# A change to a kernel

A Trainium2 kernel in raw Bass. Each change is traced through the code before it is run; then its result is given, and at the end why.

## The inputs

The reference program's inputs, by name, type and shape:

~~~text
L0_attn_a_x: float32 [8, 256, 128]
L0_attn_a_Wq: float32 [128, 1024]
L0_attn_a_Wk: float32 [128, 1024]
L0_attn_a_Wv: float32 [128, 1024]
L0_attn_a_Wo: float32 [1024, 128]
L0_attn_a_bo: float32 [128]
L0_attn_b_W_in: float32 [772, 128]
L0_attn_b_conv_w: float32 [512, 4]
L0_attn_b_conv_b: float32 [512]
L0_attn_b_dt_bias: float32 [4]
L0_attn_b_A_log: float32 [4]
L0_attn_b_D: float32 [4]
L0_attn_b_norm_w: float32 [256]
L0_attn_b_W_out: float32 [128, 256]
L0_ffn_shared_w1: float32 [512, 128]
L0_ffn_shared_w2: float32 [128, 512]
L0_ffn_experts_w1: float32 [8, 512, 128]
L0_ffn_experts_w2: float32 [8, 128, 512]
L0_ffn_gate_w: float32 [8, 128]
~~~

## The kernel

This version passes the check below. Parts that the changes do not touch are left out, as marked.

~~~python
from contextlib import ExitStack
import numpy as np
import concourse.bass as bass
from concourse import mybir
from concourse.alu_op_type import AluOpType as ALU
F32 = mybir.dt.float32
BF16 = mybir.dt.bfloat16
I32 = mybir.dt.int32
U32 = mybir.dt.uint32
ACT = mybir.ActivationFunctionType
AX = mybir.AxisListType
P = 128
B, N, D = 8, 256, 128
T = B * N // P
TB = N // P
H, DH = 16, 64
PAIRS = H // 2
EPS = 1e-5
SCALE = DH ** -0.5
LARGE = 3.0e38
def phase_semaphore(nc, sems, name):
    sems.append(nc.alloc_semaphore(name))
    return sems[-1]
def end_phase(nc, sems):
# ... lines 25 to 54 stand in the diff
        def sem(name):
            return phase_semaphore(nc, sems, name)
        wq = sb("wq", [P, H * DH])
        wk = sb("wk", [P, H * DH])
        wv = sb("wv", [P, H * DH])
        wo = sb("wo", [P, PAIRS, D])
        bo = sb("bo", [P, D])
        ident = sb("ident", [P, P])
        rel_i = sb("rel_i", [P, QW], I32)
        rel = sb("rel", [P, QW])
        relm = sb("relm", [P, QW])
        bias = sb("bias", [P, H, QW])
        XB = sb("XB", [P, T, D])
        stats = sb("stats", [P, TB, 6])
        mv = sb("mv", [P, TB, 2])
        veps = sb("veps", [P, TB])
        half = sb("half", [P, TB])
        rstd = sb("rstd", [P, TB])
        xn = sb("xn", [P, TB, D])
        xT = sb("xT", [P, N])
        qT = sb("qT", [P, PAIRS, N])
        kT = sb("kT", [P, PAIRS, N])
        V = sb("V", [P, TB, H, DH + 1])
        S = sb("S", [P, 4, QW])
        low = sb("low", [P, 4, 2])
        E = sb("E", [P, 4, QW])
        ET = sb("ET", [P, 2, 2, QW])
        rden = sb("rden", [P, 2, 4])
        O = sb("O", [P, TB, H * DH])
        OT = sb("OT", [P, PAIRS, N])
# ... lines 85 to 97 stand in the diff
        bias_ok = sem("bias_ok")
        xb_ok = sem("xb_ok")
        mean_ok = sem("mean_ok")
        stat_ok = sem("stat_ok")
        var_ok = sem("var_ok")
        rstd_ok = sem("rstd_ok")
        xn_ok = sem("xn_ok")
        s_ok = sem("s_ok")
        low_ok = sem("low_ok")
        e_ok = sem("e_ok")
        et_ps = sem("et_ps")
        et_even = sem("et_even")
        et_odd = sem("et_odd")
# ... lines 111 to 140 stand in the diff
                sp.wait_ge(clear_ok, 1)
                for layer in range(LAYERS):
                    sp.dma_start(dram[f"slots{layer}"].rearrange("(t p) d -> p t d", p=P), clear[:, :, :])\
                      .then_inc(later_in, 16)
                sp.wait_ge(later_in, 16 * (len(w) + LAYERS))
            @block.gpsimd
            def _(pool):
                pool.dma_start(bo[:, :], dram["bo"].rearrange("(a d) -> a d", a=1).broadcast_to([P, D]))\
                    .then_inc(bo_in, 16)
                pool.memset(ident[:, :], 1.0).then_inc(consts, 1)
                pool.wait_ge(consts, 1)
# ... lines 152 to 154 left out
                pool.memset(V[:, :, :, DH:DH + 1], 1.0).then_inc(consts, 1)
                pool.iota(rel_i[:, 0:P], [[-1, P]], base=0, channel_multiplier=1).then_inc(consts, 1)
                pool.iota(rel_i[:, P:QW], [[-1, N]], base=P, channel_multiplier=1).then_inc(consts, 1)
                pool.wait_ge(consts, 6)
                pool.tensor_copy(rel[:, :], rel_i[:, :]).then_inc(consts, 1)
                pool.wait_ge(consts, 7)
                pool.affine_select(out=relm[:, 0:P], in_=rel[:, 0:P], compare_op=ALU.is_ge, fill=-1e33,
                                   base=0, pattern=[[-1, P]], channel_multiplier=1).then_inc(consts, 1)
                pool.affine_select(out=relm[:, P:QW], in_=rel[:, P:QW], compare_op=ALU.is_ge, fill=-1e33,
                                   base=P, pattern=[[-1, N]], channel_multiplier=1).then_inc(consts, 1)
                pool.wait_ge(consts, 9)
                root = np.float32((2.0 ** 8) ** (1.0 / H))
                slopes = (np.float32(1.0) / root ** np.arange(1, H + 1, dtype=np.float32)) / np.float32(SCALE)
# ... lines 168 to 179 stand in the diff
                pool.memset(clear[:, :, :], 0.0).then_inc(consts, 1)
# ... lines 181 to 194 stand in the diff
                        dve.bn_aggr(mv[:, t, :], stats[:, t, :]).then_inc(mean_ok, 1)
                    dve.wait_ge(mean_ok, b * 4 + 4)
# ... lines 197 to 219 stand in the diff
                            for h in (2 * p, 2 * p + 1):
                                dve.wait_ge(bias_ok, h + 1)
                                dve.wait_ge(s_ok, b * H + h + 1)
                                if h >= 4:
                                    dve.wait_ge(e_ok, b * H + h - 3)
                                dve.sem_inc(passed, 1)
                                sc = bank[2 * (p % 2) + h % 2]
                                for q, (c0, c1) in enumerate(((0, P), (P, QW))):
                                    last = dve.tensor_tensor_reduce(
                                        S[:, h % 4, c0:c1], sc[:, c0:c1], bias[:, h, c0:c1], -SCALE, LARGE,
                                        ALU.add, ALU.min, low[:, h % 4, q:q + 1])
                                last.then_inc(low_ok, 1)
                        elif step == "turn":
                            dve.wait_ge(et_ps, b * H + 2 * p + 2)
                            if p >= 2:
                                dve.wait_ge(o_ps, b * PAIRS + p - 1)
                            dve.tensor_copy(ET[:, p % 2, 1, :], turned[1][:, 0:QW]).then_inc(et_odd, 1)
                        elif step == "values":
                            dve.wait_ge(o_ps, b * PAIRS + p + 1)
                            ov = O_ps[:, 0:4 * (DH + 1)].rearrange("p (h t d) -> p t h d", h=2, t=TB)
                            dve.reciprocal(rden[:, p % 2, :].rearrange("p (t h) -> p t h", t=TB),
                                           ov[:, :, :, DH]).then_inc(rden_ok, 1)
                            dve.wait_ge(rden_ok, b * PAIRS + p + 1)
                            for t in range(TB):
                                last = dve.tensor_tensor(
                                    O[:, t, P * p:P * p + P].rearrange("p (h d) -> p h d", h=2),
                                    ov[:, t, :, 0:DH],
# ... lines 247 to 296 stand in the diff
                            for h in (2 * p, 2 * p + 1):
                                act.wait_ge(low_ok, b * H + h + 1)
                                if h >= 4:
                                    act.wait_ge(et_ps, b * H + h - 3)
                                for q, (c0, c1) in enumerate(((0, P), (P, QW))):
                                    last = act.activation(E[:, h % 4, c0:c1], S[:, h % 4, c0:c1], ACT.Exp,
                                                          bias=low[:, h % 4, q:q + 1], scale=-1.0)
                                last.then_inc(e_ok, 1)
                        elif step == "turn":
                            act.wait_ge(et_ps, b * H + 2 * p + 1)
                            if p >= 2:
                                act.wait_ge(o_ps, b * PAIRS + p - 1)
# ... lines 309 to 373 stand in the diff
                            pe.wait_ge(et_odd, b * PAIRS + p + 1)
                            for e in range(2):
                                h = 2 * p + e
                                for t in range(TB):
                                    c = (2 * e + t) * (DH + 1)
                                    for k in range(t + 1):
                                        last = pe.matmul(O_ps[:, c:c + DH + 1],
                                                         ET[:, p % 2, e, P * (t + k):P * (t + k) + P],
                                                         V[:, k, h, :], start=(k == 0), stop=(k == t))
# ... lines 383 to 405 stand in the diff
                                    last = pe.matmul(O_ps[:, D * t:D * t + D], OT[:, c, P * t:P * t + P],
# ... lines 407 to 421 stand in the diff
NSLOT = 2 * B * N // P + E_N - 1
LAYERS = 2
ROW = D + 2
RESULTS = 2 * T * P
def slot_steps(eng, step, end):
    for j in range(7):
        step(j, j)
    with eng.Fori(0, 7) as i:
        for u in range(7, 11):
            step(i * 4 + u, u)
    for j in range(35, end):
# ... lines 433 to 435 left out
def ffn_phase(nc, sems, dram, X, w, layer):
    GROUP = 4
    GROUPS = T // GROUP
    with ExitStack() as ctx:
        def sb(name, shape, dt=F32):
            return ctx.enter_context(nc.sbuf_tensor(f"f{layer}_{name}", shape, dt))
        def sem(name):
            return phase_semaphore(nc, sems, f"f{layer}_{name}")
        stats = sb("stats", [P, T, 6])
# ... lines 445 to 449 left out
        xT = sb("xT", [P, T * P])
# ... lines 451 to 479 left out
        after = sb("after", [1, NSLOT, E_N])
# ... lines 481 to 491 left out
        bank = [ctx.enter_context(nc.psum_tensor(f"f{layer}_bank{i}", [P, 512], F32)) for i in range(8)]
# ... lines 493 to 496 left out
        xn_ok = sem("xn_ok")
        copied = sem("copied")
        xT_ps = sem("xT_ps")
        xT_ok = sem("xT_ok")
# ... lines 501 to 521 left out
        y_ps = sem("y_ps")
# ... lines 523 to 527 left out
        slots, results = dram[f"slots{layer}"], dram[f"results{layer}"]
        J = NSLOT
        def add_results(eng, g, s, done):
            eng.wait_ge(so_ok, GROUPS)
            eng.wait_ge(back[g], 16)
            for k in range(2):
                eng.tensor_tensor(X[:, s, :], X[:, s, :], Y[:, s, k, :], ALU.add).then_inc(done, 1)
                eng.wait_ge(done, 2 * g + k + 1)
        with nc.Block() as block:
            @block.sync
            def _(sp):
                def load(j, n):
                    sp.dma_start(xg[:, n % 4, :], slots[bass.ds(j * P, P), :]).then_inc(xg_in[n % 4], 16)
                def step(j, n):
                    if n + 4 < J:
                        sp.wait_ge(tag_ok, j + 1)
                        load(j + 4, n)
                sp.wait_ge(sent, 16 * 2 * T)
                for j in range(4):
                    load(j, j)
                slot_steps(sp, step, J)
                for n in range(4):
                    sp.wait_ge(y_out[n], 16 * ((J + 3 - n) // 4))
                for g in range(GROUPS):
                    s = slice(GROUP * g, GROUP * g + GROUP)
                    sp.dma_start(Y[:, s, :, :], results[0:RESULTS, :].rearrange("(p t k) d -> p t k d", p=P, k=2)
                                 [:, s, :, :]).then_inc(back[g], 16)
            @block.gpsimd
            def _(pool):
# ... lines 557 to 561 left out
                def reciprocal_root(g):
                    pool.wait_ge(mean_ok, 2 * GROUP * (g + 1))
                    s = slice(GROUP * g, GROUP * g + GROUP)
                    pool.tensor_scalar(veps[:, s], mv[:, s, 1], EPS, None, ALU.add).then_inc(veps_ok, 1)
                    pool.wait_ge(veps_ok, g + 1)
                    pool.tensor_tensor(rstd[:, s], veps[:, s], half[:, s], ALU.pow).then_inc(rstd_ok, 1)
                for g in range(GROUPS):
                    reciprocal_root(g)
# ... lines 570 to 585 left out
                for t in range(T):
                    for k in range(2):
                        pool.indirect_dma_start(
                            slots, bass.IndirectOffsetOnAxis(ap=slot_i[:, k, t:t + 1].bitcast(U32), axis=0),
                            xn[:, k, t, :], None).then_inc(sent, 16)
                def step(j, n):
                    pool.wait_ge(y_ok, j + 1)
                    pool.sem_inc(passed, 1)
                    pool.indirect_dma_start(
                        results, bass.IndirectOffsetOnAxis(ap=to[:, n % 4:n % 4 + 1].bitcast(U32), axis=0),
                        yo[:, n % 4, :], None).then_inc(y_out[n % 4], 16)
                slot_steps(pool, step, J)
                for g in range(GROUPS):
                    add_results(pool, g, slice(GROUP * g, GROUP * g + 1), pool_x)
            @block.vector
            def _(dve):
# ... lines 602 to 609 left out
                def row_stats(g):
                    for t in range(GROUP * g, GROUP * g + GROUP):
                        dve.bn_stats(stats[:, t, :], X[:, t, :]).then_inc(mean_ok, 1)
                    dve.wait_ge(mean_ok, 2 * GROUP * g + GROUP)
                    for t in range(GROUP * g, GROUP * g + GROUP):
                        dve.bn_aggr(mv[:, t, :], stats[:, t, :]).then_inc(mean_ok, 1)
                def row_norm(g):
                    dve.wait_ge(rstd_ok, g + 1)
                    for t in range(GROUP * g, GROUP * g + GROUP):
                        last = dve.tensor_scalar(xn[:, 0, t, 0:D], X[:, t, :], mv[:, t, 0:1], rstd[:, t:t + 1],
                                                 ALU.subtract, ALU.mult)
                    last.then_inc(xn_ok, 1)
                row_stats(0)
                for g in range(1, GROUPS):
                    row_stats(g)
                    row_norm(g - 1)
                row_norm(GROUPS - 1)
# ... lines 627 to 630 left out
                for k, choice in enumerate((first, second)):
                    chain(dve.tensor_reduce(best[:, k, :], L[:, :, :], AX.X, ALU.max))
                    chain(dve.tensor_tensor(eq[:, :, :], L[:, :, :], over_experts(best[:, k, :]), ALU.is_equal))
                    chain(dve.tensor_tensor(rank[:, :, :], eq[:, :, :], pr, ALU.mult))
                    chain(dve.tensor_reduce(top[:, k, :], rank[:, :, :], AX.X, ALU.max))
# ... lines 636 to 674 left out
                def weights(j, n):
# ... lines 676 to 678 left out
                    dve.tensor_copy(up[:, n % 2, :], w["e1"][:, bass.ds(start, HID)]).then_inc(up_ok, 1)
# ... lines 680 to 699 left out
            def _(act):
                for g in range(GROUPS):
                    act.wait_ge(xT_ps, g + 1)
                    act.activation(xT[:, 512 * g:512 * g + 512], bank[g][:, :], ACT.Copy).then_inc(xT_ok, 1)
                    s = slice(GROUP * g, GROUP * g + GROUP)
                    act.activation(xn[:, 1, s, 0:D], xn[:, 0, s, 0:D], ACT.Copy).then_inc(copied, 1)
# ... lines 706 to 713 left out
                def step(j, n):
                    if n < J:
                        act.wait_ge(h_ps, j + 1)
                        if n >= 2:
                            act.wait_ge(y_ps, j - 1)
                        act.activation(hT[:, n % 2, :], bank[2 + n % 2][:, :], ACT.Silu).then_inc(h_ok, 1)
                    if n >= 1:
                        act.wait_ge(tag_ok, j)
                        act.wait_ge(y_ps, j)
# ... lines 723 to 726 left out
            def _(pe):
                def logits(g):
                    pe.wait_ge(xT_ok, g + 1)
# ... lines 730 to 751 left out
                for g in range(GROUPS):
                    pe.wait_ge(xn_ok, g + 1)
                    for t in range(GROUP):
                        last = pe.transpose(bank[g][:, P * t:P * t + P], xn[:, 0, GROUP * g + t, 0:D], ident[:, :])
                    last.then_inc(xT_ps, 1)
# ... lines 757 to 778 left out
                def step(j, n):
# ... lines 780 to 792 left out
                    if n >= 1:
# ... lines 794 to 801 left out
                        last.then_inc(y_ps, 1)
# ... lines 803 to 806 left out
NH = 4
HD = 64
CH = NH * HD
TAPS = 4
def mixer_phase(nc, sems, dram, X):
# ... lines 812 to 815 left out
    with ExitStack() as ctx:
        def sb(name, shape, dt=F32):
            return ctx.enter_context(nc.sbuf_tensor(f"m_{name}", shape, dt))
        def sem(name):
            return phase_semaphore(nc, sems, f"m_{name}")
        w_in = sb("w_in", [P, 3 * CH + NH])
# ... lines 822 to 828 left out
        stats = sb("stats", [P, T, 6])
# ... lines 830 to 834 left out
        xT = sb("xT", [P, T * P])
# ... lines 836 to 868 left out
        bank = [ctx.enter_context(nc.psum_tensor(f"m_bank{i}", [P, 512], F32)) for i in range(8)]
# ... lines 870 to 875 left out
        xn_ok = sem("xn_ok")
        xT_ps = sem("xT_ps")
        xT_ok = sem("xT_ok")
# ... lines 879 to 907 left out
        y_ps = sem("y_ps")
# ... lines 909 to 915 left out
        o_ps = sem("o_ps")
        x_ok = sem("x_ok")
        with nc.Block() as block:
            @block.sync
            def _(sp):
                for name, tile in (("w_in", w_in), ("conv_w", conv_w), ("conv_b", conv_b), ("norm_w", norm_w),
                                   ("w_out", w_out)):
                    sp.dma_start(tile[:], dram[name]).then_inc(w_ok, 16)
                for name, tile in (("dt_bias", dt_bias), ("a_log", a_log), ("d_skip", d_skip)):
                    sp.dma_start(tile[:, :], dram[name].broadcast_to([P, NH])).then_inc(p_in, 16)
                sp.wait_ge(rows_ok, 1)
                sp.dma_start(dram["cum_rows"], cum_rows[:, :]).then_inc(rows_out, 16)
                sp.wait_ge(rows_out, 16)
# ... lines 929 to 934 left out
            def _(pool):
# ... lines 936 to 950 left out
                def segments(g):
                    if not (isinstance(g, int) and g == 0):
                        pool.wait_ge(decay_ok, g * ROWS)
                        pool.wait_ge(y_ps, g)
# ... lines 955 to 971 left out
                def mean_square(g):
                    pool.wait_ge(msq_ok, g + 1)
                    pool.wait_ge(x_ok, g * GT + 1)
# ... lines 975 to 978 left out
                def turn(g, has_next):
# ... lines 980 to 987 left out
            def _(dve):
# ... lines 989 to 996 left out
                with dve.Fori(0, T) as t:
                    dve.bn_stats(stats[:, bass.ds(t, 1), :], X[:, bass.ds(t, 1), :]).then_inc(stat, 1)
                dve.wait_ge(stat, T)
                for t in range(T):
                    dve.bn_aggr(mv[:, t, :], stats[:, t, :]).then_inc(stat, 1)
                n = 2 * T
                dve.wait_ge(stat, n)
                dve.tensor_scalar(veps[:, :], mv[:, :, 1], EPS, None, ALU.add).then_inc(var_ok, 1)
                dve.wait_ge(rstd_ok, 1)
                with dve.Fori(0, T) as t:
                    dve.tensor_scalar(xn[:, bass.ds(t, 1), :], X[:, bass.ds(t, 1), :], mv[:, bass.ds(t, 1), 0],
                                      rstd[:, bass.ds(t, 1)], ALU.subtract, ALU.mult).then_inc(xn_ok, 1)
                for g in range(2):
                    dve.wait_ge(xT_ps, 2 * g + 2)
                    dve.tensor_copy(xT[:, 512 * (2 * g + 1):512 * (2 * g + 2)], bank[2 * g + 1][:, :])\
                       .then_inc(xT_ok, 1)
# ... lines 1013 to 1019 left out
                dve.tensor_scalar(onep[:, :, :], small[:, :, :], 1.0, None, ALU.add).then_inc(onep_ok, 1)
# ... lines 1021 to 1040 left out
                def convolve(g):
                    for c in range(4):
                        dve.wait_ge(tap_ok, (g * 4 + c) * 2 + 2)
                        for k in range(TAPS - 1):
                            a = acc[:, c, :].rearrange("p (r l) -> p r l", r=ROWS)
                            dve.scalar_tensor_tensor(out=a, in0=U[:, c, :, k:k + N], scalar=conv_w[:, c, k:k + 1],
                                                     in1=a, op0=ALU.mult, op1=ALU.add).then_inc(conv, 1)
# ... lines 1048 to 1052 left out
                dve.sem_inc(y1_ok, 1)
                dve.sem_inc(x_ok, 1)
                def turn(g, has_next):
# ... lines 1056 to 1081 left out
                    for q in range(ROWS):
                        dve.wait_ge(y_ps, g + 1)
# ... lines 1084 to 1091 left out
                    dve.tensor_scalar(msq[:, :], ssq[:, :], 1.0 / CH, EPS, ALU.mult, ALU.add).then_inc(msq_ok, 1)
                    dve.wait_ge(yr_ok, g + 1)
                    dve.wait_ge(o_ps, g + 1)
                    for t in range(GT):
                        Xt = X[:, bass.ds(g * GT + t, 1), :].rearrange("p a d -> p (a d)")
                        dve.scalar_tensor_tensor(out=Xt, in0=bank[6][:, D * t:D * t + D], scalar=yr[:, t:t + 1],
                                                 in1=Xt, op0=ALU.mult, op1=ALU.add).then_inc(x_ok, 1)
# ... lines 1099 to 1102 left out
            def _(act):
                for g in range(2):
                    act.wait_ge(xT_ps, 2 * g + 1)
                    act.activation(xT[:, 1024 * g:1024 * g + 512], bank[2 * g][:, :], ACT.Copy).then_inc(xT_ok, 1)
# ... lines 1107 to 1112 left out
                def taps(g):
                    for c in range(4):
                        act.wait_ge(xbc_ps, g * 4 + c + 1)
                        ps = bank[(0, 1, 2, 7)[c]][:, :]
                        act.activation(U[:, c, :, TAPS - 1:TAPS - 1 + N], ps.rearrange("p (r l) -> p r l", r=ROWS),
                                       ACT.Copy).then_inc(tap_ok, 1)
# ... lines 1119 to 1131 left out
                act.sem_inc(ssq_ok, 1)
                def turn(g, has_next):
# ... lines 1134 to 1136 left out
                    for q in range(ROWS):
                        act.wait_ge(x_ps, g * ROWS + q + 1)
                        act.wait_ge(xdt_ok, g * ROWS + q + 1)
                        act.activation(xs[:, q * TB:q * TB + TB, :], bank[q][:, :].rearrange("p (t c) -> p t c", t=TB),
                                       ACT.Copy).then_inc(xs_ok, 1)
# ... lines 1142 to 1145 left out
                    for t in range(GT):
                        act.wait_ge(yg_ok, g * ROWS + t // TB + 1)
# ... lines 1148 to 1157 left out
            def _(pe):
                pe.wait_ge(consts, 9)
                pe.wait_ge(xn_ok, T)
                for t in range(T):
                    last = pe.transpose(bank[t // 4][:, P * (t % 4):P * (t % 4) + P], xn[:, t, :], ident[:, :])
                    if t % 4 == 3:
                        last.then_inc(xT_ps, 1)
                pe.wait_ge(xT_ok, 4)
# ... lines 1166 to 1170 left out
                def project(g):
                    for c in range(4):
                        pe.matmul(bank[(0, 1, 2, 7)[c]][:, :], w_in[:, CH + P * c:CH + P * c + P],
                                  xT[:, bass.ds(g * ROWS * N, ROWS * N)], start=True, stop=True).then_inc(xbc_ps, 1)
# ... lines 1175 to 1188 left out
                def turn(g, has_next):
# ... lines 1190 to 1215 left out
                    last.then_inc(y_ps, 1)
# ... lines 1217 to 1222 left out
                    pe.wait_ge(x_ok, g * GT + 1)
# ... lines 1224 to 1227 left out
                    last.then_inc(o_ps, 1)
# ... lines 1229 to 1232 left out
def hybrid_kernel(nc, dram, out, phases="afmf"):
    dram = dict(dram)
    for layer in range(LAYERS):
        dram[f"slots{layer}"] = nc.dram_tensor(f"slots{layer}", [NSLOT * P, ROW], F32).ap()
        dram[f"results{layer}"] = nc.dram_tensor(f"results{layer}", [RESULTS + NSLOT * P, D], F32).ap()
    dram["cum_rows"] = nc.dram_tensor("cum_rows", [T * NH, P], F32).ap()
    with ExitStack() as ctx:
        X = ctx.enter_context(nc.sbuf_tensor("X", [P, T, D], F32))
# ... lines 1241 to 1244 left out
        for phase in phases:
            if phase == "a":
                attention_phase(nc, sems, dram, X, w)
            elif phase == "f":
                ffn_phase(nc, sems, dram, X, w, layer)
                layer += 1
            elif phase == "m":
                mixer_phase(nc, sems, dram, X)
            end_phase(nc, sems)
        with nc.Block() as block:
            @block.sync
            def _(sp):
                sp.dma_start(out.rearrange("(t p) d -> p t d", p=P), X[:, :, :]).then_inc(stored, 16)
                sp.wait_ge(stored, 16)
# ... lines 1259 to 1275 left out
def kernel(**inputs):
# ... lines 1277 to 1280 left out
    dram = {n[3:]: nc.dram_tensor(n, list(a.shape), F32, kind="ExternalInput").ap() for n, a in arrays.items()}
# ... lines 1282 to 1285 left out
~~~

## The check

Each version is built for the chip and then run in the instruction-level simulator with its race detector on. The run must end, and the outputs must be finite and agree with the reference within bounds. A version can fail by a data race, a semaphore race, a deadlock, NaN or inf, wrong values, a read of memory that it has not written, or a refusal by the build. The simulator fills memory that was never written with NaN and refuses most reads of bytes that still belong to an earlier tile. The race detector takes semaphore waits and drains, with what follows from them, as order. Queue order serves between TensorE's matmuls and transposes, except in the row-tile case below; on another engine it does not order a compute instruction's write after an earlier compute instruction's read, whatever the distance. It also counts as data races, when nothing orders them, two engines on one PSUM bank and 32-partition quadrant, reads included; two matmuls from different row tiles of one tiling mode into one bank and quadrant; and two Pool instructions in which different Q7 cores both read or both write the same 16 partitions, the cores being counted from each operand's start partition. A wait on an engine's compute instruction covers its earlier compute instructions. Most reads of SBUF or PSUM bytes last written under another tensor's name are refused, padding included.

## Change 1, to the kernel above

~~~diff
--- before.py
+++ after.py
@@ -25,30 +25,31 @@
     nc.clear_and_free_semaphores(sems)
     nc.all_engine_barrier()
     sems.clear()
-def attention_steps(has_next):
+def attention_steps(behind, jobs, ahead):
     s = []
     for p in range(PAIRS):
         s.append(("scores", p))
+        if jobs:
+            s.append(("q", p))
+        if p == 1 and behind:
+            s.append(("project", 0))
         if p >= 1:
             s.append(("turn", p - 1))
         s.append(("exps", p))
+        if jobs:
+            s.append(("k", p))
         if p >= 2:
             s.append(("values", p - 2))
         if p >= 3:
             s.append(("outT", p - 3))
-        if has_next and p == 3:
-            s.append(("stats", 0))
-        if has_next and p == 4:
-            s.append(("norm", 0))
-        if has_next and p == 5:
-            s.append(("xT", 0))
-    jobs = [("job", j) for j in range(20)] if has_next else []
-    s += jobs[0:3] + [("turn", 7), ("values", 6), ("outT", 5)]
-    s += jobs[3:8] + [("values", 7), ("outT", 6)] + jobs[8:16] + [("outT", 7)] + jobs[16:20]
-    return s + [("project", 0)]
+        if ahead and p in (3, 5):
+            s.append(("stats" if p == 3 else "norm", 0))
+    v = [[("v", i)] if jobs else [] for i in range(4)]
+    s += v[0] + [("turn", 7), ("values", 6)] + v[1] + [("outT", 5), ("values", 7)]
+    s += v[2] + [("outT", 6)] + v[3] + [("outT", 7)]
+    return s + ([("xT", 0)] if ahead else []) + ([("project", 1)] if not jobs else [])
 def attention_phase(nc, sems, dram, X, w):
     QW = 3 * P
-    JOBS = 20
     with ExitStack() as ctx:
         def sb(name, shape, dt=F32):
             return ctx.enter_context(nc.sbuf_tensor(name, shape, dt))
@@ -85,13 +86,15 @@
         bank = [ctx.enter_context(nc.psum_tensor(f"bank{i}", [P, 512], F32)) for i in range(8)]
         turned = [bank[4], bank[5]]
         O_ps, side = bank[6], bank[7]
-        job_bank = [bank[7], bank[0], bank[1]]
+        job = bank[3]
+        v_bank = [bank[1], bank[2], bank[3], bank[4]]
         clear = sb("clear", [P, NSLOT, ROW])
         clear_i = sb("clear_i", [P, NSLOT], I32)
         later_in = sem("later_in")
         clear_ok = sem("clear_ok")
         x_in = sem("x_in")
-        w_in = sem("w_in")
+        x_rest = sem("x_rest")
+        w_in = {name: sem(f"{name}_in") for name in ("wq", "wk", "wv")}
         wo_in = sem("wo_in")
         bo_in = sem("bo_in")
         consts = sem("consts")
@@ -111,30 +114,36 @@
         o_ps = sem("o_ps")
         rden_ok = sem("rden_ok")
         o_ok = sem("o_ok")
-        side_ps = sem("side_ps")
-        side_ok = sem("side_ok")
-        job_ps = sem("job_ps")
-        job_act = sem("job_act")
-        job_dve = sem("job_dve")
+        outT_ps = sem("outT_ps")
+        outT_ok = sem("outT_ok")
+        xT_ps = sem("xT_ps")
+        xT_ok = sem("xT_ok")
+        q_ps = sem("q_ps")
+        q_ok = sem("q_ok")
+        k_ps = sem("k_ps")
+        k_ok = sem("k_ok")
+        v_ps = sem("v_ps")
+        v_even = sem("v_even")
+        v_odd = sem("v_odd")
         y_ps = sem("y_ps")
         x_ok = sem("x_ok")
         passed = sem("passed")
-        STEPS = attention_steps(True)
-        LAST = attention_steps(False)
-        SIDES = PAIRS + 1
-        def side_index(step, p, steps):
-            return 3 if step == "xT" else p + (p > 2 and steps is STEPS)
-        TURN_BEFORE_JOB = {0: 4, 3: 5, 9: 6, 18: 7}
-        JOB_BEFORE_TURN = {5: 0, 6: 6, 7: 15}
+        def v_part(i):
+            return V[:, i // 2, 8 * (i % 2):8 * (i % 2) + 8, 0:DH]
+        def rows(run, eng):
+            run(0, attention_steps(False, True, True))
+            with eng.Fori(1, B - 2) as b:
+                run(b, attention_steps(True, True, True))
+            run(B - 2, attention_steps(True, True, False))
+            run(B - 1, attention_steps(True, False, False))
         with nc.Block() as block:
             @block.sync
             def _(sp):
-                for g in range(2):
-                    sp.dma_start(X[:, 8 * g:8 * g + 8, :],
-                                 dram["x"].rearrange("(t p) d -> p t d", p=P)[:, 8 * g:8 * g + 8, :])\
-                      .then_inc(x_in, 16)
-                    if g == 0:
-                        sp.wait_ge(x_in, 16)
+                x_tiles = dram["x"].rearrange("(t p) d -> p t d", p=P)
+                sp.dma_start(X[:, 0:2 * TB, :], x_tiles[:, 0:2 * TB, :]).then_inc(x_in, 16)
+                for name, tile in (("wq", wq), ("wk", wk), ("wv", wv)):
+                    sp.dma_start(tile[:, :], dram[name]).then_inc(w_in[name], 16)
+                sp.dma_start(X[:, 2 * TB:T, :], x_tiles[:, 2 * TB:T, :]).then_inc(x_rest, 16)
                 sp.dma_start(wo[:, :, :], dram["wo"].rearrange("(c p) d -> p c d", p=P)).then_inc(wo_in, 16)
                 for name in w:
                     sp.dma_start(w[name][:, :], dram[name]).then_inc(later_in, 16)
@@ -168,12 +177,14 @@
                 def reciprocal_root(b):
                     pool.wait_ge(var_ok, b + 1)
                     pool.tensor_tensor(rstd[:, :], veps[:, :], half[:, :], ALU.pow).then_inc(rstd_ok, 1)
-                reciprocal_root(0)
+                for b in range(2):
+                    reciprocal_root(b)
                 for h in range(H):
                     pool.tensor_scalar(bias[:, h, :], relm[:, :], float(slopes[h]), None, ALU.mult)\
                         .then_inc(bias_ok, 1)
                 pool.wait_ge(bo_in, 16)
-                pool.wait_ge(x_in, 32)
+                pool.wait_ge(x_in, 16)
+                pool.wait_ge(x_rest, 16)
                 pool.tensor_tensor(XB[:, :, :], X[:, :, :],
                                    bo[:, :].rearrange("p (a d) -> p a d", a=1).broadcast_to([P, T, D]),
                                    ALU.add).then_inc(xb_ok, 1)
@@ -181,14 +192,13 @@
                 pool.iota(clear_i[:, :], [[P, NSLOT]], base=RESULTS, channel_multiplier=1).then_inc(consts, 1)
                 pool.wait_ge(consts, 11)
                 pool.tensor_copy(clear[:, :, D], clear_i[:, :]).then_inc(clear_ok, 1)
-                with pool.Fori(1, B) as b:
+                with pool.Fori(2, B) as b:
                     reciprocal_root(b)
             @block.vector
             def _(dve):
                 def row_stats(b):
                     for t in range(TB):
                         dve.bn_stats(stats[:, t, :], X[:, bass.ds(b * TB + t, 1), :]).then_inc(mean_ok, 1)
-                    dve.wait_ge(x_in, 32)
                     dve.wait_ge(mean_ok, b * 4 + 2)
                     dve.sem_inc(passed, 1)
                     for t in range(TB):
@@ -197,23 +207,20 @@
                     dve.tensor_scalar(veps[:, :], mv[:, :, 1], EPS, None, ALU.add).then_inc(var_ok, 1)
                 def row_norm(b):
                     dve.wait_ge(rstd_ok, b + 1)
+                    if not (isinstance(b, int) and b == 0):
+                        dve.wait_ge(xT_ps, b)
                     for t in range(TB):
                         last = dve.tensor_scalar(xn[:, t, :], X[:, bass.ds(b * TB + t, 1), :],
                                                  mv[:, t, 0:1], rstd[:, t:t + 1], ALU.subtract, ALU.mult)
                     last.then_inc(xn_ok, 1)
-                def project_out(b, j):
-                    if j % 2 == 0:
-                        return
-                    dve.wait_ge(job_ps, b * JOBS + j + 1)
-                    copy_job(dve.tensor_copy, j).then_inc(job_dve, 1)
-                def copy_job(copy, j):
-                    ps = job_bank[j % 3]
-                    if j < 16:
-                        dst = qT if j % 4 in (0, 3) else kT
-                        return copy(dst[:, j // 2, :], ps[:, 0:N])
-                    t, half_v = (j - 16) // 2, (j - 16) % 2
-                    return copy(V[:, t, 8 * half_v:8 * half_v + 8, 0:DH],
-                                ps[:, :].rearrange("p (h d) -> p h d", d=DH))
+                def k_out(b, p, ps):
+                    dve.wait_ge(k_ps, b * PAIRS + p + 1)
+                    dve.tensor_copy(kT[:, p, :], ps[:, 0:N]).then_inc(k_ok, 1)
+                def v_out(b, i):
+                    if i % 2:
+                        dve.wait_ge(v_ps, b * 4 + i + 1)
+                        dve.tensor_copy(v_part(i), v_bank[i][:, :].rearrange("p (h d) -> p h d", d=DH))\
+                           .then_inc(v_odd, 1)
                 def run(b, steps):
                     for step, p in steps:
                         if step == "scores":
@@ -247,50 +254,46 @@
                                     rden[:, p % 2, 2 * t:2 * t + 2].rearrange("p (h a) -> p h a", a=1)
                                     .broadcast_to([P, 2, DH]), ALU.mult)
                             last.then_inc(o_ok, 1)
+                            if p == PAIRS - 1 and ("v", 0) in steps:
+                                v_out(b + 1, 1)
+                        elif step == "v" and p == 3:
+                            v_out(b + 1, p)
+                        elif step == "k":
+                            k_out(b + 1, p, job)
                         elif step == "stats":
-                            row_stats(b + 1)
+                            row_stats(b + 2)
                         elif step == "norm":
-                            row_norm(b + 1)
-                        elif step == "job":
-                            project_out(b + 1, p)
+                            row_norm(b + 2)
                         elif step == "project":
-                            dve.wait_ge(y_ps, b + 1)
+                            r = b - 1 + p
+                            dve.wait_ge(y_ps, r + 1)
                             dve.wait_ge(xb_ok, 1)
-                            dve.tensor_tensor(X[:, bass.ds(b * TB, TB), :],
+                            dve.tensor_tensor(X[:, bass.ds(r * TB, TB), :],
                                               O_ps[:, 0:TB * D].rearrange("p (t d) -> p t d", t=TB),
-                                              XB[:, bass.ds(b * TB, TB), :], ALU.add).then_inc(x_ok, 1)
-                dve.sem_inc(x_ok, 1)
+                                              XB[:, bass.ds(r * TB, TB), :], ALU.add).then_inc(x_ok, 1)
                 dve.wait_ge(x_in, 16)
-                row_stats(0)
-                row_norm(0)
-                for j in range(JOBS):
-                    project_out(0, j)
-                with dve.Fori(0, B - 1) as b:
-                    run(b, STEPS)
-                run(B - 1, LAST)
+                for b in range(2):
+                    row_stats(b)
+                    row_norm(b)
+                for p in range(PAIRS):
+                    k_out(0, p, turned[1])
+                for i in range(4):
+                    v_out(0, i)
+                dve.wait_ge(x_rest, 16)
+                rows(run, dve)
             @block.scalar
             def _(act):
-                act.dma_start(wq[:, :], dram["wq"]).then_inc(w_in, 16)
-                act.wait_ge(w_in, 16)
-                act.dma_start(wk[:, :], dram["wk"]).then_inc(w_in, 16)
-                act.wait_ge(w_in, 32)
-                act.dma_start(wv[:, :], dram["wv"]).then_inc(w_in, 16)
-                def job_out(b, j):
-                    if j % 2:
-                        return
-                    act.wait_ge(job_ps, b * JOBS + j + 1)
-                    ps = job_bank[j % 3]
-                    if j < 16:
-                        dst = qT if j % 4 in (0, 3) else kT
-                        act.activation(dst[:, j // 2, :], ps[:, 0:N], ACT.Copy).then_inc(job_act, 1)
-                    else:
-                        t, half_v = (j - 16) // 2, (j - 16) % 2
-                        act.activation(V[:, t, 8 * half_v:8 * half_v + 8, 0:DH],
-                                       ps[:, :].rearrange("p (h d) -> p h d", d=DH), ACT.Copy)\
-                           .then_inc(job_act, 1)
-                def side_out(b, step, p, dst, steps):
-                    act.wait_ge(side_ps, b * SIDES + side_index(step, p, steps) + 2)
-                    act.activation(dst, side[:, 0:N], ACT.Copy).then_inc(side_ok, 1)
+                def q_out(b, p):
+                    act.wait_ge(q_ps, b * PAIRS + p + 1)
+                    act.activation(qT[:, p, :], job[:, 0:N], ACT.Copy).then_inc(q_ok, 1)
+                def v_out(b, i):
+                    if i % 2 == 0:
+                        act.wait_ge(v_ps, b * 4 + i + 1)
+                        act.activation(v_part(i), v_bank[i][:, :].rearrange("p (h d) -> p h d", d=DH), ACT.Copy)\
+                           .then_inc(v_even, 1)
+                def xT_out(b):
+                    act.wait_ge(xT_ps, b + 1)
+                    act.activation(xT[:, :], side[:, 0:N], ACT.Copy).then_inc(xT_ok, 1)
                 def run(b, steps):
                     for step, p in steps:
                         if step == "exps":
@@ -309,65 +312,77 @@
                             act.activation(ET[:, p % 2, 0, :], turned[0][:, 0:QW], ACT.Copy)\
                                .then_inc(et_even, 1)
                         elif step == "outT":
-                            side_out(b, step, p, OT[:, p, :], steps)
+                            act.wait_ge(outT_ps, b * PAIRS + p + 1)
+                            act.activation(OT[:, p, :], side[:, 0:N], ACT.Copy).then_inc(outT_ok, 1)
+                        elif step == "q":
+                            q_out(b + 1, p)
+                        elif step == "v" and p == 2:
+                            act.wait_ge(o_ps, b * PAIRS + PAIRS)
+                            v_out(b + 1, 0)
+                            v_out(b + 1, 2)
                         elif step == "xT":
-                            side_out(b, step, p, xT[:, :], steps)
-                        elif step == "job":
-                            job_out(b + 1, p)
-                act.wait_ge(side_ps, 1)
-                act.activation(xT[:, :], side[:, 0:N], ACT.Copy).then_inc(side_ok, 1)
-                for j in range(JOBS):
-                    job_out(0, j)
-                with act.Fori(0, B - 1) as b:
-                    run(b, STEPS)
-                run(B - 1, LAST)
+                            xT_out(b + 2)
+                xT_out(0)
+                for p in range(PAIRS):
+                    q_out(0, p)
+                for i in range(4):
+                    v_out(0, i)
+                xT_out(1)
+                rows(run, act)
             @block.tensor
             def _(pe):
-                def transposes_x():
+                def transposes_x(b):
+                    pe.wait_ge(xn_ok, b + 1)
                     for t in range(TB):
                         last = pe.transpose(side[:, P * t:P * t + P], xn[:, t, :], ident[:, :])
-                    last.then_inc(side_ps, 1)
-                def job_free(b, j):
-                    pe.wait_ge(job_dve if j % 2 else job_act, b * (JOBS // 2) + j // 2 + 1)
-                def job(b, j):
-                    if j >= 3:
-                        job_free(b, j - 3)
-                    ps = job_bank[j % 3]
-                    if j < 16:
-                        c = j // 2
-                        w = wq if j % 4 in (0, 3) else wk
-                        pe.matmul(ps[:, 0:N], w[:, P * c:P * c + P], xT[:, :], start=True, stop=True)\
-                          .then_inc(job_ps, 1)
-                    else:
-                        t, half_v = (j - 16) // 2, (j - 16) % 2
-                        pe.matmul(ps[:, :], xT[:, P * t:P * t + P], wv[:, 512 * half_v:512 * half_v + 512],
-                                  start=True, stop=True).then_inc(job_ps, 1)
+                    last.then_inc(xT_ps, 1)
+                def q_chunk(b, p):
+                    pe.matmul(job[:, 0:N], wq[:, P * p:P * p + P], xT[:, :], start=True, stop=True)\
+                      .then_inc(q_ps, 1)
+                def k_chunk(b, p, ps):
+                    pe.matmul(ps[:, 0:N], wk[:, P * p:P * p + P], xT[:, :], start=True, stop=True)\
+                      .then_inc(k_ps, 1)
+                def v_quarter(b, i):
+                    pe.matmul(v_bank[i][:, :], xT[:, P * (i // 2):P * (i // 2) + P],
+                              wv[:, 512 * (i % 2):512 * (i % 2) + 512], start=True, stop=True).then_inc(v_ps, 1)
                 def run(b, steps):
+                    behind = ("project", 0) in steps
+                    jobs = ("v", 0) in steps
+                    ahead = ("xT", 0) in steps
                     for step, p in steps:
                         if step == "scores":
                             if p == 0:
-                                for j in (17, 18, 19):
-                                    job_free(b, j)
-                            if p >= 2:
-                                pe.wait_ge(low_ok, b * H + 2 * p - 2)
+                                pe.wait_ge(q_ok, (b + 1) * PAIRS)
+                                pe.wait_ge(k_ok, (b + 1) * PAIRS)
                             for h in (2 * p, 2 * p + 1):
-                                rows = slice(DH * (h % 2), DH * (h % 2) + DH)
-                                sc = bank[2 * (p % 2) + h % 2]
-                                pe.matmul(sc[:, 0:P], qT[rows, p, 0:P], kT[rows, p, 0:P], start=True, stop=True)
-                                pe.matmul(sc[:, P:QW], qT[rows, p, P:N], kT[rows, p, :], start=True, stop=True)\
+                                if h >= 3:
+                                    pe.wait_ge(low_ok, b * H + h - 2)
+                                elif h == 1:
+                                    pe.wait_ge(v_even, b * 2 + 1)
+                                elif h == 2:
+                                    pe.wait_ge(v_odd, b * 2 + 1)
+                                r = slice(DH * (h % 2), DH * (h % 2) + DH)
+                                sc = bank[h % 3]
+                                pe.matmul(sc[:, 0:P], qT[r, p, 0:P], kT[r, p, 0:P], start=True, stop=True)
+                                pe.matmul(sc[:, P:QW], qT[r, p, P:N], kT[r, p, :], start=True, stop=True)\
                                   .then_inc(s_ok, 1)
                         elif step == "turn":
                             for h in (2 * p, 2 * p + 1):
                                 pe.wait_ge(e_ok, b * H + h + 1)
                                 if p >= 1:
                                     pe.wait_ge(et_odd if h % 2 else et_even, b * PAIRS + p)
+                                elif h == 0:
+                                    pe.wait_ge(v_odd, b * 2 + 2)
                                 for k in range(3):
                                     last = pe.transpose(turned[h % 2][:, P * k:P * k + P],
                                                         E[:, h % 4, P * k:P * k + P], ident[:, :])
                                 last.then_inc(et_ps, 1)
                         elif step == "values":
                             if p == 0:
-                                pe.wait_ge(x_ok, b + 1)
+                                if behind:
+                                    pe.wait_ge(x_ok, b)
+                                pe.wait_ge(v_even, b * 2 + 2)
+                                pe.wait_ge(v_odd, b * 2 + 2)
                             else:
                                 pe.wait_ge(o_ok, b * PAIRS + p)
                             pe.wait_ge(et_even, b * PAIRS + p + 1)
@@ -383,23 +398,40 @@
                             last.then_inc(o_ps, 1)
                         elif step == "outT":
                             pe.wait_ge(o_ok, b * PAIRS + p + 1)
-                            pe.wait_ge(side_ok, b * SIDES + side_index(step, p, steps) + 1)
-                            if p in JOB_BEFORE_TURN and steps is STEPS:
-                                job_free(b + 1, JOB_BEFORE_TURN[p])
+                            if p >= 1:
+                                pe.wait_ge(outT_ok, b * PAIRS + p)
+                            elif jobs:
+                                pe.wait_ge(xT_ok, b + 2)
+                            else:
+                                pe.wait_ge(outT_ok, b * PAIRS)
                             for t in range(TB):
                                 last = pe.transpose(side[:, P * t:P * t + P], O[:, t, P * p:P * p + P], ident[:, :])
-                            last.then_inc(side_ps, 1)
+                            last.then_inc(outT_ps, 1)
                         elif step == "xT":
-                            pe.wait_ge(xn_ok, b + 2)
-                            pe.wait_ge(side_ok, b * SIDES + side_index(step, p, steps) + 1)
-                            transposes_x()
-                        elif step == "job":
-                            if p in TURN_BEFORE_JOB:
-                                pe.wait_ge(side_ok, b * SIDES + side_index("outT", TURN_BEFORE_JOB[p], steps) + 2)
-                            job(b + 1, p)
+                            pe.wait_ge(outT_ok, b * PAIRS + PAIRS)
+                            transposes_x(b + 2)
+                        elif step == "q":
+                            if p == 0:
+                                pe.wait_ge(xT_ok, b + 2)
+                                pe.wait_ge(v_even, b * 2 + 2)
+                            else:
+                                pe.wait_ge(k_ok, (b + 1) * PAIRS + p)
+                            q_chunk(b + 1, p)
+                        elif step == "k":
+                            pe.wait_ge(q_ok, (b + 1) * PAIRS + p + 1)
+                            k_chunk(b + 1, p, job)
+                        elif step == "v":
+                            if p == 0:
+                                pe.wait_ge(low_ok, b * H + H)
+                            elif p == 2:
+                                pe.wait_ge(k_ok, (b + 2) * PAIRS)
+                            elif p == 3:
+                                pe.wait_ge(et_even, b * PAIRS + PAIRS)
+                            v_quarter(b + 1, p)
                         elif step == "project":
-                            pe.wait_ge(side_ok, b * SIDES + SIDES + (steps is STEPS))
-                            pe.wait_ge(o_ok, b * PAIRS + PAIRS)
+                            r = b - 1 + p
+                            pe.wait_ge(outT_ok, r * PAIRS + PAIRS)
+                            pe.wait_ge(o_ok, r * PAIRS + PAIRS)
                             pe.wait_ge(wo_in, 16)
                             for t in range(TB):
                                 for c in range(PAIRS):
@@ -407,15 +439,19 @@
                                                      wo[:, c, :], start=(c == 0), stop=(c == PAIRS - 1))
                             last.then_inc(y_ps, 1)
                 pe.wait_ge(consts, 9)
-                pe.wait_ge(xn_ok, 1)
-                transposes_x()
-                pe.wait_ge(side_ok, 1)
-                pe.wait_ge(w_in, 48)
-                for j in range(JOBS):
-                    job(0, j)
-                with pe.Fori(0, B - 1) as b:
-                    run(b, STEPS)
-                run(B - 1, LAST)
+                transposes_x(0)
+                pe.wait_ge(xT_ok, 1)
+                for p in range(PAIRS):
+                    pe.wait_ge(*((w_in["wq"], 16) if p == 0 else (q_ok, p)))
+                    q_chunk(0, p)
+                    pe.wait_ge(*((w_in["wk"], 16) if p == 0 else (k_ok, p)))
+                    k_chunk(0, p, turned[1])
+                pe.wait_ge(w_in["wv"], 16)
+                pe.wait_ge(q_ok, PAIRS)
+                for i in range(4):
+                    v_quarter(0, i)
+                transposes_x(1)
+                rows(run, pe)
 E_N = 8
 HID = 512
 HC = HID // P
~~~

### Trace

1. Hunks in order.
 - `attention_steps(behind, jobs, ahead)`: new order. Q and K chunks sit beside the scores, V quarters in the tail, and `project` is deferred into the next row.
 - Banks: `job = bank[3]`, `v_bank` = banks 1 to 4. Semaphores `x_rest` and per-weight `w_in` are added.
 - `side_*`/`job_*` semaphores are replaced by `outT_*`, `xT_*`, `q_*`, `k_*`, `v_*`. `rows` runs row 0, a loop 1..B-3, row 6, row 7.
 - SP: X in two loads, with the weights between them.
 - Pool: roots 0 and 1 precede the bias, the loop starts at 2, and `x_rest` is awaited.
 - DVE: `row_norm` waits on `xT_ps`; `k_out` and `v_out` are new; stats and norm work on b+2; `project` uses r = b-1+p.
 - ACT: weight DMAs removed; `q_out`, `v_out`, `xT_out` added.
 - PE: scores go to `bank[h % 3]` with waits per head; the q, k, v steps are new.

2. Prologue, semaphores. PE runs `transposes_x(0)` after `xn_ok` 1. DVE gets there through `x_in` 16, `row_stats(0)` and `rstd_ok` 1. ACT's `xT_out(0)` waits `xT_ps` 1 and gives `xT_ok` 1. PE then alternates `q_chunk(0,p)` into bank 3 and `k_chunk(0,p)` into `turned[1]` = bank 5. q at p waits `q_ok` p and k waits `k_ok` p, so each bank is drained first. DVE's `row_norm(1)` waits `xT_ps` 1 and `rstd_ok` 2, and Pool's `reciprocal_root(1)` now stands before the bias loop, so `xn_ok` 2 arrives. No cycle shows here.

3. Does `xT_out(1)` overwrite `xT` under the V quarters? `transposes_x(1)` is issued after all four `v_quarter(0,i)`, and ACT waits `xT_ps` 2. A wait on a PE instruction covers its earlier ones, so the V reads of `xT` are done. `v_quarter(0,2)` goes to bank 3 after `pe.wait_ge(q_ok, PAIRS)`, so the last Q chunk has left. This place closes on that wait.

4. Row 0, list `attention_steps(False, True, True)`. The PE order begins scores 0, q 0, k 0, scores 1, q 1, turn 0, k 1, scores 2, q 2, turn 1, k 2, values 0. DVE's begins scores 0, k 0, scores 1, turn 0, k 1, scores 2. Scores 0 on PE waits `q_ok` 8 and `k_ok` 8, both met by the prologue. h=1 waits `v_even` 1 for bank 1, and h=2 waits `v_odd` 1 for bank 2. These match `v_bank[0]` and `v_bank[1]`.

5. Where do the readers of the scores look? PE writes `sc = bank[h % 3]`. The DVE loop lies in old lines 220 to 246, between the hunk ending at 219 and the one starting at 247, so it is unchanged: `sc = bank[2 * (p % 2) + h % 2]`. With h = 2p + e this equals `bank[h % 4]`. By hand:
 - h=0: PE 0, DVE 0.
 - h=1: PE 1, DVE 1.
 - h=2: PE 2, DVE 2.
 - h=3: PE 0, DVE 3.
 - h=4: PE 1, DVE 0.
 - h=5: PE 2, DVE 1.
 - h=6: PE 0, DVE 2.
 
 From h=3 on, DVE generally reads a bank that does not hold that head's scores.

6. What else is in bank 3 at h=3? It is `job`. DVE's two `tensor_tensor_reduce` calls for h=3 read `bank[3][:, 0:128]` and `[:, 128:384]` after `s_ok` 4. PE's next step after scores 1 is q 1: `pe.wait_ge(k_ok, (b + 1) * PAIRS + p)` is `k_ok` 9, then a matmul into `job[:, 0:256]`. `k_ok` 9 comes from DVE's k 0 copy, which stands before scores 1 in DVE's queue. It therefore says nothing about the h=3 read, which comes later. Does another wait cover it? PE's waits up to that matmul are `xT_ok` 2, `v_even`, `q_ok` 9 for k 0, and `low_ok` 1 at h=3, which covers h=0 only. None reaches `low_ok` 4. In the other direction, DVE's h=3 read waits on PE only through `s_ok` 4, which precedes q 1. The PE write and the DVE read of the same bytes of bank 3 have no order. That is a data race, in the very first row.

7. A second pair in the same place: ACT's `q_out(1,1)` reads `job` after `q_ps` 10, with nothing tying it to DVE's h=3 read. The PSUM page of the Trainium skill says two engines on one bank and quadrant collide, reads against reads included, and that the hardware does not arbitrate.

8. Next heads: DVE's h=4 read is of bank 0. PE's write to bank 0 for h=6 waits `low_ok` h-2 = 4, which covers heads 0 to 3 only. DVE's h=4 read gives `low_ok` 5, so it is also unordered with that write. The waits `h - 2` assume a three-bank rotation on both sides. The finding of step 6 repeats at every row.

9. Could a hang come sooner? Turn 0 needs `e_ok` 1 and 2, which come from ACT after `low_ok` 1 and 2, and from PE's `s_ok`. Its h=0 branch waits `v_odd` 2, given by DVE's prologue. q 0 waits `xT_ok` 2, given by ACT before `rows`. k p waits `q_ok` 8+p+1, which ACT gives in its q step ahead of its exps. The tail: v 0 waits `low_ok` 16, v 1 precedes values 7 on PE, and DVE's `v_out(b + 1, 1)` follows its values 7 work. ACT waits `o_ps` 8 at v 2, and PE has issued values 7 by then. All counts are reachable; the wrong bank index does not change a count. No deadlock.

10. Semaphore roles: `q_ok`, `v_even`, `xT_ok` and `outT_ok` are incremented by ACT alone; `k_ok` and `v_odd` by DVE alone; `wq`, `wk` and `wv` each have their own semaphore, and `x_in` and `x_rest` one DMA each. No wait can be met by mixed increments.

11. `project` 0 at row b: r = b-1, `O_ps` bank 6. `values` p=0 waits `x_ok` b when `behind`, so the DVE add has read bank 6 first. In row 7 the final `project` 1 uses r = b. `x_ok` counts run 1 per row, and the former extra `sem_inc` is gone along with the b+1 wait. This closes.

12. Weighing. Unwritten memory is not met at h=3: bank 3 columns 0:512 were written by `v_quarter(0,2)` and later chunks, so the read gives finite but foreign numbers. The values would be wrong at the end, but the unordered PE write and DVE read of bank 3 is met in row 0, on the second pair, and the race detector reports order rather than luck of timing. Wrong values rank second. The forecast is a data race on PSUM bank 3, from the unchanged `bank[2 * (p % 2) + h % 2]` beside the new `bank[h % 3]`.

Verdict before the run: it fails with a data race (chance of passing: 2 in 100).

### Result

The version failed with a data race.

~~~text
PsumBankConflict: PSUM bank conflict (core 0): DVE READ(bank3) and the earlier PE WRITE(bank3) both use PSUM bank 3, partitions 0-31, and nothing orders them: the earlier instruction is PE instruction #35 and engine DVE is only synchronized with PE instructions through #34.
Prior Instruction I-1647 :  PE Matmult wait:S[k_ok]>=9 out=[dt.float32@bank3_set:[[512, 128], [1, 256]]] in=[dt.float32@xT_set:[[256, 128], [1, 256]], dt.float32@wq_set+128:[[1024, 128], [1, 128]]] start_tensor_calc=True stop_tensor_calc=True tile_size=(128, 128) tile_position=(0, 0)  update:S[q_ps]++1
Current Instruction I-193 : DVE TENSOR_TENSOR_REDUCE_ADD_MIN out=[dt.float32@S_set+1152:[[1536, 128], [1, 128]], dt.float32@low_set+6:[[8, 128], [1, 1]]] in=[dt.float32@bank3_set:[[512, 128], [1, 128]], dt.float32@bias_set+1152:[[6144, 128], [1, 128]], 300000000000000000000000000000000000000, -0.125] isa_opcode=174 verify=True op_name=TENSOR_TENSOR_REDUCE_ADD_MIN rd1_en=True subdim=0 shape=CustomDveShape.TTSS imm2=0.0 row=1 perf_max=0 stateful=False 
~~~

## Trying a fix

Steps 5 and 6 found this. PE #35 is `q_chunk(1, 1)`, the q 1 matmul waiting `k_ok` 9; the DVE read is head 3, since `S_set+1152` is 3 times 384. The repair must make DVE use PE's `bank[h % 3]`, which keeps bank 3 free as `job`.

~~~diff
--- before.py
+++ after.py
@@ -231,5 +231,5 @@
                                     dve.wait_ge(e_ok, b * H + h - 3)
                                 dve.sem_inc(passed, 1)
-                                sc = bank[2 * (p % 2) + h % 2]
+                                sc = bank[h % 3]
                                 for q, (c0, c1) in enumerate(((0, P), (P, QW))):
                                     last = dve.tensor_tensor_reduce(
~~~

Both sides now rotate over banks 0 to 2. PE's `low_ok` wait for `h - 2` covers head h-3, the bank's previous user, and v 0 waits for all 16 heads before the row turns over. Bank 3 is left to the q and k chunks and one V quarter, each drained before reuse. No count or space changes. The remaining risk is a second fault in the rewritten schedule that the first one hid. Chance of passing: 88 in 100.

The patched version passed the check.

The pass confirms that with both sides on `bank[h % 3]` the check finds no unordered pair and the values agree; the patched version was not run on a chip. The one line cures the fault, adds no wait and gives up no part of the change. Mending PE back to four banks would not do alone: bank 3 would then hold scores as well as `job`, and would need new waits.

## Why change 1 failed

The deciding rule is that two engines may not use one PSUM bank and quadrant without an order between them. The message states it for this pair, and the PSUM page of the Trainium skill gives the hardware side.

Before the change the DVE line matched an identical line on PE, and `job_bank` held banks 7, 0 and 1, so bank 3 held scores only.

A chip is harmed: that page gives an error and wrong data for a collision, and the code alone feeds foreign numbers to the softmax (not run).

The trace in hindsight. The forecast was right, by the true cause: steps 5 and 6 named the very pair, the q 1 matmul and the h=3 read.

Step 8 is false in "The finding of step 6 repeats at every row": row 7 runs `attention_steps(True, False, False)`, which has no q step, so it repeats in rows 0 to 6 only. Step 6's list "PE's waits up to that matmul are" leaves out `v_odd` 1 at h=2, and `q_ok` 8 and `k_ok` 8 at scores 0. They change nothing, since all three counts come from the prologue.

The second pairs of steps 7 and 8 are absent from the patched version: no scores read `job`, and h=6 waits `low_ok` 4, which covers h=3 on bank 0. Its pass also bears out, for the simulator, the conclusions of steps 9 to 11 that nothing deadlocks and no count is mixed.

To carry over. When a change re-maps a PSUM rotation on the writing engine, compute the bank index for each trip on every reading engine, including lines between the hunks, and check who else now owns the banks that the old index still reaches.
